# Rescheduling the router's LayerNorm transpose, logits and position steps across the PE, ScalarE and VectorE streams of the attention group loop

A Trainium2 kernel in raw Bass, reviewed for correctness before it was run.

## The reference

~~~python
import numpy as np
import jax
import jax.numpy as jnp
def _softmax(x, axis=-1):
    return jax.nn.softmax(x, axis=axis)
def _gelu(x):
    return jax.nn.gelu(x, approximate=True)
def _silu(x):
    return jax.nn.silu(x)
def _sigmoid(x):
    return jax.nn.sigmoid(x)
def _layernorm(x, axis=-1, eps=1e-05):
    m = jnp.mean(x, axis=axis, keepdims=True)
    v = jnp.var(x, axis=axis, keepdims=True)
    return (x - m) / jnp.sqrt(v + eps)
def _scatter_add(tgt, idx, src, axis=0):
    return tgt.at[idx].add(src)
def _segment_sum(src, seg, n):
    return jax.ops.segment_sum(src, seg, n)
kernel_name = 'mk_xattn_ffn_d1_seqx_r8_1c531d'
def setup_inputs(seed: int=0):
    np.random.seed(seed)
    _w = jnp.asarray
    def _rec_inputs():
        import jax
        import jax.numpy as jnp
        _rk = jax.random.key(seed)
        x = -0.0002928 + 1 * jax.random.normal(jax.random.fold_in(_rk, 1), (32, 128, 128), jnp.float32)
        _lenS = 128 - jax.random.randint(jax.random.fold_in(_rk, 7), (32,), 0, max(1, 128 // 4) + 1, jnp.int32)
        _lenS2 = 128 - jax.random.randint(jax.random.fold_in(_rk, 8), (32,), 0, max(1, 128 // 4) + 1, jnp.int32)
        _ctx_1024P = jax.random.normal(jax.random.fold_in(_rk, 11), (32, 16, 128), jnp.float32)
        _ctx_1024c = jax.random.dirichlet(jax.random.fold_in(_rk, 511), 0.3 * jnp.ones((16,), jnp.float32), (32, 128))
        _ctx_1024t = jnp.einsum('bsk,bkd->bsd', _ctx_1024c, _ctx_1024P)
        _ctx_1024t = _ctx_1024t * jax.lax.rsqrt(jnp.mean(jnp.square(_ctx_1024t)) + 1e-12) * 0.953939
        ctx_1024 = -1.39393e-06 + 0.999914 * (_ctx_1024t + 0.3 * jax.random.normal(jax.random.fold_in(_rk, 611), (32, 128, 128), jnp.float32))
        return (x, ctx_1024)
    x, ctx_1024 = _rec_inputs()
    def _L0_xattn_setup():
        import jax, jax.numpy as jnp
        import numpy as np
        import math
        HIDDEN = 128
        HEADS = 16
        HEAD = HIDDEN // HEADS
        SCALE_BASE = 512.0
        def _gammas(heads):
            return 1.0 - jnp.exp(jnp.linspace(math.log(1.0 / 32.0), math.log(1.0 / 512.0), heads))
        def _xpos(x, downscale):
            S, d = (x.shape[2], x.shape[3])
            half = d // 2
            base_scale = (jnp.arange(0, d, 2, dtype=jnp.float32) + 0.4 * d) / (1.4 * d)
            pos = jnp.arange(S, dtype=jnp.float32)
            scale = base_scale[None, :] ** (pos / SCALE_BASE)[:, None]
            if downscale:
                scale = 1.0 / scale
            inv_freq = 1.0 / 10000.0 ** (jnp.arange(half, dtype=jnp.float32) / half)
            sinusoid = pos[:, None] * inv_freq[None, :]
            sin = jnp.repeat(jnp.sin(sinusoid) * scale, 2, axis=-1)
            cos = jnp.repeat(jnp.cos(sinusoid) * scale, 2, axis=-1)
            x1 = x[..., ::2]
            x2 = x[..., 1::2]
            rot = jnp.stack([-x2, x1], axis=-1).reshape(x.shape)
            return x * cos + rot * sin
        def _decay_mask(S, gammas):
            n = jnp.arange(S)[:, None]
            m = jnp.arange(S)[None, :]
            diff = (n - m).astype(jnp.float32)
            mask = n >= m
            pw = jnp.maximum(diff, 0.0)[None, :, :]
            return jnp.where(mask[None, :, :], gammas[:, None, None] ** pw, 0.0)
        def retention_forward(Q, K, V):
            B, S, _ = Q.shape
            def split(x, hd):
                return x.reshape(B, S, HEADS, hd).transpose(0, 2, 1, 3)
            q = _xpos(split(Q, HEAD), downscale=False)
            k = _xpos(split(K, HEAD), downscale=True)
            v = split(V, HEAD)
            D = _decay_mask(S, _gammas(HEADS).astype(Q.dtype))
            scores = jnp.einsum('bhsd,bhtd->bhst', q, k) * D[None]
            out = jnp.einsum('bhst,bhtd->bhsd', scores, v)
            return out.transpose(0, 2, 1, 3).reshape(B, S, HEADS * HEAD)
        key = jax.random.key(seed)
        kq, kk, kv = jax.random.split(key, 3)
        B, S = (2, 256)
        return {'Q': jax.random.normal(kq, (B, S, HIDDEN), dtype=jnp.float32), 'K': jax.random.normal(kk, (B, S, HIDDEN), dtype=jnp.float32), 'V': jax.random.normal(kv, (B, S, HIDDEN), dtype=jnp.float32)}
    _L0_xattn_all = _L0_xattn_setup()
    _L0_xattn_in = {k: v for k, v in _L0_xattn_all.items() if k in ()}
    del _L0_xattn_all
    def _L0_ffn_setup():
        import jax, jax.numpy as jnp
        import numpy as np
        TOPK = 2
        EPS = 1e-06
        key = jax.random.key(seed)
        ks = jax.random.split(key, 8)
        b, t, d, h, n = (2, 128, 128, 256, 16)
        x = jax.random.normal(ks[0], (b, t, d), dtype=jnp.float32)
        router_w = jax.random.normal(ks[1], (n, d), dtype=jnp.float32) * (1.0 / np.sqrt(d))
        router_bias = jnp.zeros((n,), dtype=jnp.float32)
        bank_mag = jax.random.normal(ks[2], (n, d, h), dtype=jnp.float32) * (1.0 / np.sqrt(d))
        bank_freq = jax.random.uniform(ks[3], (n, d, h), dtype=jnp.float32, minval=0.5, maxval=2.0) * (1.0 / np.sqrt(d))
        bank_phase = jax.random.uniform(ks[4], (n, h), dtype=jnp.float32, minval=-0.3, maxval=0.3)
        bank_down = jax.random.normal(ks[5], (n, h, d), dtype=jnp.float32) * (1.0 / np.sqrt(h))
        norm_w = jnp.ones((d,), dtype=jnp.float32)
        return {'x': x, 'router_w': router_w, 'router_bias': router_bias, 'bank_mag': bank_mag, 'bank_freq': bank_freq, 'bank_phase': bank_phase, 'bank_down': bank_down, 'norm_w': norm_w}
    _L0_ffn_all = _L0_ffn_setup()
    _L0_ffn_in = {k: v for k, v in _L0_ffn_all.items() if k in ('router_w', 'router_bias', 'bank_mag', 'bank_freq', 'bank_phase', 'bank_down', 'norm_w')}
    del _L0_ffn_all
    return {'x': x, 'ctx_1024': ctx_1024, 'L0_ffn_router_w': _L0_ffn_in['router_w'], 'L0_ffn_router_bias': _L0_ffn_in['router_bias'], 'L0_ffn_bank_mag': _L0_ffn_in['bank_mag'], 'L0_ffn_bank_freq': _L0_ffn_in['bank_freq'], 'L0_ffn_bank_phase': _L0_ffn_in['bank_phase'], 'L0_ffn_bank_down': _L0_ffn_in['bank_down'], 'L0_ffn_norm_w': _L0_ffn_in['norm_w']}
def reference(x, ctx_1024, L0_ffn_router_w, L0_ffn_router_bias, L0_ffn_bank_mag, L0_ffn_bank_freq, L0_ffn_bank_phase, L0_ffn_bank_down, L0_ffn_norm_w):
    import jax
    import jax.numpy as jnp
    def _L0_xattn_ref(Q, K, V):
        import jax, jax.numpy as jnp
        import numpy as np
        import math
        HIDDEN = 128
        HEADS = 16
        HEAD = HIDDEN // HEADS
        SCALE_BASE = 512.0
        def _gammas(heads):
            return 1.0 - jnp.exp(jnp.linspace(math.log(1.0 / 32.0), math.log(1.0 / 512.0), heads))
        def _xpos(x, downscale):
            S, d = (x.shape[2], x.shape[3])
            half = d // 2
            base_scale = (jnp.arange(0, d, 2, dtype=jnp.float32) + 0.4 * d) / (1.4 * d)
            pos = jnp.arange(S, dtype=jnp.float32)
            scale = base_scale[None, :] ** (pos / SCALE_BASE)[:, None]
            if downscale:
                scale = 1.0 / scale
            inv_freq = 1.0 / 10000.0 ** (jnp.arange(half, dtype=jnp.float32) / half)
            sinusoid = pos[:, None] * inv_freq[None, :]
            sin = jnp.repeat(jnp.sin(sinusoid) * scale, 2, axis=-1)
            cos = jnp.repeat(jnp.cos(sinusoid) * scale, 2, axis=-1)
            x1 = x[..., ::2]
            x2 = x[..., 1::2]
            rot = jnp.stack([-x2, x1], axis=-1).reshape(x.shape)
            return x * cos + rot * sin
        def _decay_mask(S, gammas):
            n = jnp.arange(S)[:, None]
            m = jnp.arange(S)[None, :]
            diff = (n - m).astype(jnp.float32)
            mask = n >= m
            pw = jnp.maximum(diff, 0.0)[None, :, :]
            return jnp.where(mask[None, :, :], gammas[:, None, None] ** pw, 0.0)
        def retention_forward(Q, K, V):
            B, S, _ = Q.shape
            def split(x, hd):
                return x.reshape(B, S, HEADS, hd).transpose(0, 2, 1, 3)
            q = _xpos(split(Q, HEAD), downscale=False)
            k = _xpos(split(K, HEAD), downscale=True)
            v = split(V, HEAD)
            D = _decay_mask(S, _gammas(HEADS).astype(Q.dtype))
            scores = jnp.einsum('bhsd,bhtd->bhst', q, k) * D[None]
            out = jnp.einsum('bhst,bhtd->bhsd', scores, v)
            return out.transpose(0, 2, 1, 3).reshape(B, S, HEADS * HEAD)
        return retention_forward(Q, K, V)
    def _L0_ffn_ref(x, router_w, router_bias, bank_mag, bank_freq, bank_phase, bank_down, norm_w):
        import jax, jax.numpy as jnp
        import numpy as np
        TOPK = 2
        EPS = 1e-06
        b, t, d = x.shape
        scores = jnp.einsum('btd,nd->btn', x, router_w) + router_bias
        topv, topi = jax.lax.top_k(scores, TOPK)
        weights = jax.nn.softmax(topv, axis=-1)
        fx = x.reshape(b * t, d)
        mag = jnp.einsum('td,ndh->tnh', fx, bank_mag)
        freq = jnp.einsum('td,ndh->tnh', fx, bank_freq)
        hidden = jnp.tanh(mag) * jnp.cos(jax.nn.softplus(freq) + 0.1 + bank_phase[None, :, :])
        out_all = jnp.einsum('tnh,nhd->tnd', hidden, bank_down)
        ti = topi.reshape(b * t, TOPK)
        sel = jnp.take_along_axis(out_all, ti[:, :, None], axis=1)
        out = jnp.einsum('tkd,tk->td', sel, weights.reshape(b * t, TOPK)).reshape(b, t, d)
        out = out * jax.lax.rsqrt(jnp.mean(out * out, axis=-1, keepdims=True) + EPS) * norm_w
        return out
    x = x + _L0_xattn_ref(_layernorm(x, axis=-1), ctx_1024, ctx_1024)
    x = x + _L0_ffn_ref(_layernorm(x, axis=-1), L0_ffn_router_w, L0_ffn_router_bias, L0_ffn_bank_mag, L0_ffn_bank_freq, L0_ffn_bank_phase, L0_ffn_bank_down, L0_ffn_norm_w)
    return x
_drawn_inputs = setup_inputs
def setup_inputs(seed=0):
    import zlib
    import numpy as np
    out = dict(_drawn_inputs(seed))
    spreads = {'L0_ffn_router_bias': (0.0, 0.8), 'L0_ffn_norm_w': (1.0, 0.6)}
    factors = {'L0_ffn_router_w': 3.021,
     'L0_ffn_bank_mag': 2.84,
     'L0_ffn_bank_freq': 8.0,
     'L0_ffn_bank_phase': 8.0,
     'L0_ffn_bank_down': 2.848}
    for name, (base, spread) in spreads.items():
        noise = np.random.default_rng([zlib.crc32(name.encode()), seed]).standard_normal(out[name].shape)
        drawn = base * np.exp(spread * noise) if base else spread * noise
        out[name] = jnp.asarray(drawn.astype(out[name].dtype))
    for name, factor in factors.items():
        out[name] = (out[name] * factor).astype(out[name].dtype)
    return out
~~~

## The kernel before

This version passed the check below.

Parts that the change does not touch are left out, as marked.

~~~python
from contextlib import ExitStack
import numpy as np
import concourse.bass as bass
from concourse import mybir
F32 = mybir.dt.float32
BF16 = mybir.dt.bfloat16
I32 = mybir.dt.int32
U32 = mybir.dt.uint32
ALU = mybir.AluOpType
ACT = mybir.ActivationFunctionType
AX = mybir.AxisListType
P = 128
B = 32
HEADS = 16
HEAD = P // HEADS
JH = 4
CHUNKS = 4
CHUNK = P // CHUNKS
GRP = 4
NG = B // GRP
E = 16
H = 256
K = 2
TOK = B * P
ROW = 132
REG = TOK + P
NULL_ROW = E * REG
NT = TOK * K // P + E
TG = 8
PAIRS = TG // 2
NTG = NT // TG
ZEROED = 10
DROP = 1 << 20
LN_EPS, RMS_EPS = 1e-5, 1e-6
TWO_PI = 2 * np.pi
MAGIC = 1.5 * 2.0 ** 23
C_CQ, C_SQ, C_CK, C_SK, C_CAUSAL, C_IDENT, C_BEFORE, C_ONES, C_HEAD, C_SELECT = (P * i for i in range(10))
C_IOTA = 10 * P
C_BASE = C_IOTA + E
C_TILE = C_BASE + E
C_END = C_TILE + NT
# ... lines 42 to 69 left out
def wait(eng, sem, value):
    if not isinstance(value, int) or value > 0:
        eng.wait_ge(sem, value)
def build(nc, x, ctx_in, router_w, router_bias, bank_mag, bank_freq, bank_phase, bank_down, norm_w,
          consts, rows_of, out):
    xg = nc.dram_tensor("routed_rows", (NULL_ROW + P, ROW), F32).ap()
    yg = nc.dram_tensor("expert_outputs", (K * TOK, P), F32).ap()
# ... lines 77 to 80 left out
    with ExitStack() as st:
        def sb(name, cols, dt=F32, parts=P):
            return st.enter_context(nc.sbuf_tensor(name, [parts, cols], dt))
        def sem(name):
            return st.enter_context(nc.semaphore(name))
# ... lines 86 to 144 left out
        ps = st.enter_context(nc.psum_tensor("ps", [P, 8, 512], F32))
        SC, P_STATE = [ps[:, i, :] for i in range(2)], ps[:, 2, 0:3 * P]
        PQ, PK = ps[:, 4, :], ps[:, 5, :]
        P_OT, P_X2 = ps[:, 6, 0:P], ps[:, 6, :]
        P_O, P_LG, P_POS, P_CNT = ps[:, 7, 0:P], ps[:, 7, P:P + GRP * E], ps[:, 7, 256:256 + GRP * E], ps[:, 7, 384:384 + E]
        P_XT, P_HT, P_DOWN = [ps[:, 4, 0:2 * P], ps[:, 7, 0:2 * P]], ps[:, 5, :], ps[:, 6, 0:2 * P]
        identity = cst[:, C_IDENT:C_IDENT + P]
        names = """waited consts_in x_in ctx_in w_in freq_in freq_scaled small_in phase_in tables_ready pow_ready zero_ready rw_turned rw_copied
            ln1_stats ln1_mv ln1_var ln1_rstd ln1_shift ln2_stats ln2_mv ln2_var ln2_rstd ln2_shift
            xn_done q_mul q_exp k_mul k_exp q_turned k_turned q_copied k_copied v_exp v_before
            state_sum state_done
            scores_done masked_done av_done ot_copied o_turned x2_done
            xln_done xln_turned xln_copied logits_done
            lg_done max_done maxi_done ixf_done oh_done sel_done pos_done posb_done prod_done slf_done slot_done
            row_copied row_id msum_done macc_done macc_copied rows_scattered v12_done
# ... lines 160 to 168 left out
        def wait_apart(eng, *counts):
            for c, v in counts:
                if not isinstance(v, int) or v > 0:
                    eng.wait_ge(c, v)
                    eng.sem_inc(s["waited"], 1)
# ... lines 174 to 189 left out
        def groups_loop(eng, body):
# ... lines 191 to 194 left out
            for G in range(NG - 1, NG + 2):
                body(G)
        def is_in(G, lo, hi):
            return not isinstance(G, int) or lo <= G < hi
        def tiles_loop(eng, body):
            for T in range(4):
# ... lines 201 to 206 left out
        def table(eng, t, T, max_val):
            _, values = nc.values_load_multi_w_load_instructions(
                t[0:1, bass.ds(T * TG, TG)], engines=[eng.engine], min_val=0, max_val=max_val,
                skip_runtime_bounds_check_because="the table is made of sums of counts, and capped where it is written")
            return values
        def results_loop(eng, body):
            body(0, 0)
# ... lines 214 to 219 left out
        def t_in(T, lo, hi):
            return not isinstance(T, int) or lo <= T < hi
        block = st.enter_context(nc.Block())
        @block.sync
        def _(sp):
# ... lines 225 to 250 left out
            def tiles(T, par):
                if not t_in(T, 0, NTG):
                    return
                wait_apart(sp, (s["idx_copied"], T - 1), (s["xt_turned"], PAIRS * (T - 1)))
# ... lines 255 to 259 left out
            def load_outputs(g, par):
                if not t_in(g, 0, NG):
                    return
                wait_apart(sp, (o12_in[par], 16 * (g - par)))
# ... lines 264 to 273 left out
        def _(pe):
            pe.wait_ge(s["consts_in"], 16)
            pe.wait_ge(s["small_in"], 64)
            pe.transpose(P_LG[:, 0:E], rw[:, :], identity[0:E, 0:E]).then_inc(s["rw_turned"], 1)
            def turn_qk(m, par):
                pe.wait_ge(s["q_exp"], m + 1)
                wait(pe, s["q_copied"], m)
# ... lines 281 to 284 left out
                wait(pe, s["k_copied"], m)
                for g in range(4):
                    mm = pe.transpose(PK[:, g * P:(g + 1) * P], kexp[par][:, g * P:(g + 1) * P], identity)
                mm.then_inc(s["k_turned"], 1)
                pe.wait_ge(s["v_before"], 3 * m + 3)
                wait(pe, s["state_done"], m)
                for g in range(4):
                    mm = pe.matmul(ps[32 * g:32 * g + 32, 2, 0:3 * P], kexp[par][:, g * (P + 32):g * (P + 32) + 32],
                                   before_v[par], start=True, stop=True)
                mm.then_inc(s["state_sum"], 1)
            def scores(n, i):
                par = i % 2
                pe.wait_ge(s["q_copied"], n + 1)
                pe.wait_ge(s["k_copied"], n + 1)
                wait(pe, s["masked_done"], n - 1)
                for g in range(4):
                    for c in range(CHUNKS):
                        rows = slice(c * CHUNK, (c + 1) * CHUNK)
                        mm = pe.matmul(SC[par][rows, g * P:(g + 1) * P],
                                       kT[par][:, g * P + c * CHUNK:g * P + (c + 1) * CHUNK],
                                       qT[i].rearrange("p (j s) -> p j s", j=JH)[:, :, rows], start=True, stop=True)
                mm.then_inc(s["scores_done"], 1)
            def values(n, par, turned_groups):
                pe.wait_ge(s["masked_done"], n + 1)
                pe.wait_ge(s["v_exp"], 4 * n + 4)
                wait(pe, s["ot_copied"], n)
                wait(pe, s["xln_copied"], turned_groups)
                for j in range(JH):
                    for g in range(4):
                        h = slice((4 * g + j) * 32, (4 * g + j + 1) * 32)
                        mm = pe.matmul(P_OT[32 * g:32 * g + 32, j * CHUNK:(j + 1) * CHUNK], vexp[par][:, h], sm[par][:, h],
                                       start=True, stop=True)
                mm.then_inc(s["av_done"], 1)
            def outputs(n, i, lg_groups, pos_groups):
                pe.wait_ge(s["ot_copied"], n + 1)
                pe.wait_ge(s["state_done"], n + 1)
                wait(pe, s["x2_done"], n)
                wait(pe, s["lg_done"], lg_groups)
                wait(pe, s["posb_done"], pos_groups)
                for j in range(JH):
                    for c in range(1, CHUNKS):
                        pe.matmul(head_view(P_O[c * CHUNK:(c + 1) * CHUNK, :])[:, j],
                                  qT[i][:, j * P + c * CHUNK:j * P + (c + 1) * CHUNK],
                                  head_view(state[i][:, (c - 1) * P:c * P])[:, j], start=True, stop=False)
                    for c in range(CHUNKS):
                        mm = pe.matmul(head_view(P_O[c * CHUNK:(c + 1) * CHUNK, :])[:, j], oT[:, j * CHUNK:(j + 1) * CHUNK],
                                       cst[:, C_SELECT + c * CHUNK:C_SELECT + (c + 1) * CHUNK], start=(c == 0), stop=True)
                mm.then_inc(s["o_turned"], 1)
            def turn_xln(R):
                pe.wait_ge(s["xln_done"], GRP * R + GRP)
                wait(pe, s["ot_copied"], GRP * R + 6 if not isinstance(R, int) else min(GRP * R + 6, B))
                for b in range(GRP):
                    mm = pe.transpose(P_X2[:, b * P:(b + 1) * P], xln[:, b * P:(b + 1) * P], identity)
                mm.then_inc(s["xln_turned"], 1)
            def logits(R):
                pe.wait_ge(s["xln_copied"], R + 1)
                pe.wait_ge(s["x2_done"], GRP * R + 6 if not isinstance(R, int) else min(GRP * R + 6, B))
                for b in range(GRP):
                    mm = pe.matmul(P_LG[:, b * E:(b + 1) * E], xlnT[:, b * P:(b + 1) * P], rwT[:, :], start=True, stop=True)
                mm.then_inc(s["logits_done"], 1)
            def positions(R):
                pe.wait_ge(s["sel_done"], R + 1)
                pe.wait_ge(s["macc_copied"], R + 1)
                pe.wait_ge(s["x2_done"], GRP * R + 8 if not isinstance(R, int) else min(GRP * R + 8, B))
                pe.matmul(P_POS, before_b[:, :], msel[:, :], start=True, stop=False)
                for b in range(GRP - 1):
                    pe.matmul(P_POS[:, (b + 1) * E:].rearrange("p (b e) -> p b e", e=E), ones_b[:, :],
                              msel[:, b * E:(b + 1) * E].unsqueeze(1).to_broadcast([P, GRP - 1 - b, E]), start=False, stop=False)
                pe.matmul(P_POS.rearrange("p (b e) -> p b e", e=E), ones_b[:, :],
                          macc_b[:, :].unsqueeze(1).to_broadcast([P, GRP, E]), start=False, stop=True).then_inc(s["pos_done"], 1)
            pe.wait_ge(s["rw_copied"], 1)
            turn_qk(0, 0)
            def body(G):
                for i in range(GRP):
                    n = GRP * G + i
                    if is_in(G, 0, NG):
                        scores(n, i)
                    if i == 3 and is_in(G, 1, NG + 1):
                        turn_xln(G - 1)
                    if is_in(G, 0, NG) and not (isinstance(G, int) and n + 1 >= B):
                        turn_qk(n + 1, (i + 1) % 2)
                    if not isinstance(G, int) or 0 <= n - 2 < B:
                        outputs(n - 2, (i - 2) % 4, G - 1, G - 1 if i >= 2 else G - 2)
                    if not isinstance(G, int) or 0 <= n - 1 < B:
                        values(n - 1, (i + 1) % 2, G if i == 3 else G - 1)
                    if i == 3 and is_in(G, 1, NG + 1):
                        logits(G - 1)
                    if i == 1 and is_in(G, 2, NG + 2):
                        positions(G - 2)
            groups_loop(pe, body)
            pe.wait_ge(s["macc_copied"], NG + 1)
            pe.matmul(P_CNT, ones_b[:, :], macc_b[:, :], start=True, stop=True).then_inc(s["cnt_done"], 1)
            pe.wait_ge(s["w_in"], 32)
            pe.wait_ge(s["freq_scaled"], 1)
            pe.wait_ge(s["tab_ready"], 1)
            def turn_x(T, par, p):
                m = PAIRS * T + p
                wait(pe, s["xt_copied"], m - 1)
                for i in range(2):
                    t = 2 * p + i
                    mm = pe.transpose(P_XT[p % 2][:, i * P:(i + 1) * P], xt[par][:, t * ROW:t * ROW + P], identity)
                mm.then_inc(s["xt_turned"], 1)
            def turn_h(m, q):
                pe.wait_ge(s["hid_done"], m + 1)
                wait(pe, s["h_copied"], m)
                for c in range(4):
                    mm = pe.transpose(P_HT[:, c * P:(c + 1) * P], hb[q][:, c * P:(c + 1) * P], identity)
                mm.then_inc(s["h_turned"], 1)
            def mag_freq(m, q, experts):
                wait(pe, s["tanh_done"], m - 1)
                wait(pe, s["abs_done"], m - 1)
                wait(pe, s["relu_done"], 2 * (m - 1))
                pe.wait_ge(s["xt_copied"], m + 1)
                for i, e in enumerate(experts):
                    for c in range(2):
                        mm = pe.matmul(ps[:, 2 * q + c, i * H:(i + 1) * H], xtT[q][:, i * P:(i + 1) * P],
                                       wmf[:, bass.ds(e * (2 * H) + c * H, H)], start=True, stop=True)
                mm.then_inc(s["mf_done"], 1)
            def down(m, q, experts):
                pe.wait_ge(s["h_copied"], m + 1)
                wait(pe, s["o_copied"], m)
                for i, e in enumerate(experts):
                    for c in range(2):
                        mm = pe.matmul(P_DOWN[:, i * P:(i + 1) * P], hT[q][:, (2 * i + c) * P:(2 * i + c + 1) * P],
                                       wdn[:, bass.ds(e * (2 * P) + c * P, P)], start=(c == 0), stop=(c == 1))
                mm.then_inc(s["down_done"], 1)
            def tiles(T, par):
                first, last = t_in(T, 0, NTG), t_in(T, 2, NTG + 2)
                if first:
                    new = table(pe, te_i, T, E - 1)
                    pe.wait_ge(xt_in[par], 64 * (T - par) + 128)
                    turn_x(T, par, 0)
                for p in range(PAIRS):
                    q = p % 2
                    if first and p + 1 < PAIRS:
                        turn_x(T, par, p + 1)
                    if first:
                        mag_freq(PAIRS * T + p, q, new[2 * p:2 * p + 2])
                    if last and p == 0:
                        old = table(pe, te_i, T - 2, E - 1)
                    if last:
# ... lines 426 to 432 left out
        def _(act):
# ... lines 434 to 438 left out
                wait(act, s["scores_done"], m - 1)
                act.copy(qT[i][:, :], PQ).then_inc(s["q_copied"], 1)
                act.wait_ge(s["k_turned"], m + 1)
                act.copy(kT[par][:, :], PK).then_inc(s["k_copied"], 1)
            def expand_v(m, g, par):
                wait_apart(act, (s["ctx_in"], 16 * g + 16), (s["av_done"], m - 1))
                for c in range(CHUNKS):
                    rows = slice(c * CHUNK, (c + 1) * CHUNK)
                    act.copy(vexp[par][rows, :].rearrange("p (h c d) -> p h c d", c=CHUNKS, d=HEAD)[:, :, c, :],
                             batch(ca, m)[rows, :].rearrange("p (h d) -> p h d", d=HEAD)).then_inc(s["v_exp"], 1)
            def earlier_v(m, g, par):
                wait_apart(act, (s["ctx_in"], 16 * g + 16), (s["state_sum"], m - 1))
                for c in range(1, CHUNKS):
                    act.copy(before_v[par][0:c * CHUNK, (c - 1) * P:c * P],
                             batch(ca, m)[0:c * CHUNK, :]).then_inc(s["v_before"], 1)
            def normalise_q(m, g, i):
                if i == 0:
                    act.wait_ge(s["ln1_shift"], g + 1)
                wait(act, s["q_mul"], 2 * (m - 1))
                act.activation(xn[i % 2][:, :], batch(xa, m), ACT.Identity, scale=rstd1[:, bass.ds(m, 1)],
                               bias=shift1[:, bass.ds(m, 1)]).then_inc(s["xn_done"], 1)
            def normalise(R):
                act.wait_ge(s["ln2_shift"], R + 1)
                wait(act, s["row_copied"], K * R)
                for b in range(GRP):
                    n = GRP * R + b
                    act.activation(xln[:, b * P:(b + 1) * P], batch(xa, n), ACT.Identity, scale=rstd2[:, bass.ds(n, 1)],
                                   bias=shift2[:, bass.ds(n, 1)]).then_inc(s["xln_done"], 1)
            def copy_rows(R):
                wait(act, s["rows_scattered"], 16 * GRP * K * R)
                act.wait_ge(s["xln_done"], GRP * R + GRP)
                rows = rowb[:, :].rearrange("p (b k w) -> p b k w", b=GRP, k=K)
                for k in range(K):
                    act.copy(rows[:, :, k, 0:P], xln[:, :].rearrange("p (b f) -> p b f", b=GRP)).then_inc(s["row_copied"], 1)
            act.wait_ge(s["zero_ready"], ZEROED)
            for i in range(2):
                earlier_v(i, 0, i)
                normalise_q(i, 0, i)
            take_qk(0, 0)
            expand_v(0, 0, 0)
            def body(G):
                for i in range(GRP):
                    n = GRP * G + i
                    more = is_in(G, 0, NG) and not (isinstance(G, int) and n + 1 >= B)
                    if is_in(G, 0, NG) and not (isinstance(G, int) and n + 2 >= B):
                        normalise_q(n + 2, G + (i + 2) // GRP, (i + 2) % GRP)
                    if i == 1 and is_in(G, 2, NG + 2):
                        copy_rows(G - 2)
                    if more:
                        take_qk(n + 1, (i + 1) % 4)
                    if i == 3 and is_in(G, 1, NG + 1):
                        act.wait_ge(s["xln_turned"], G)
                        wait(act, s["logits_done"], G - 1)
                        act.copy(xlnT[:, :], P_X2).then_inc(s["xln_copied"], 1)
                    if not isinstance(G, int) or 0 <= n - 1 < B:
                        act.wait_ge(s["av_done"], n)
                        wait(act, s["o_turned"], n - 1)
                        act.copy(oT[:, :], P_OT).then_inc(s["ot_copied"], 1)
                    if more:
                        expand_v(n + 1, G + (i + 1) // GRP, (i + 1) % 2)
                    if is_in(G, 0, NG) and not (isinstance(G, int) and n + 2 >= B):
                        earlier_v(n + 2, G + (i + 2) // GRP, i % 2)
                    if i == 2 and is_in(G, 1, NG + 1):
                        normalise(G - 1)
            groups_loop(act, body)
            act.wait_ge(s["freq_in"], 16)
            freqs = wmf[:, :].rearrange("d (e m h) -> d e m h", e=E, m=2)[:, :, 1, :]
            act.activation(freqs, freqs, ACT.Copy, scale=float(1 / TWO_PI)).then_inc(s["freq_scaled"], 1)
            act.wait_ge(s["phase_in"], 16)
            act.activation(phase[:, :], phase[:, :], ACT.Copy, scale=float(1 / TWO_PI),
                           bias=float((0.1 + np.pi / 2) / TWO_PI)).then_inc(s["phase_ready"], 1)
            act.wait_ge(s["wdiff"], 1)
            act.activation(wtmp[:, :], wtmp[:, :], ACT.Exp).then_inc(s["wexp"], 1)
            def sine(T, par, p):
                m = PAIRS * T + p
                cols = slice(p * 2 * H, (p + 1) * 2 * H)
                act.wait_ge(s["theta_done"], m + 1)
                act.activation(rr[par][:, cols], rr[par][:, cols], ACT.Sin, scale=float(-TWO_PI)).then_inc(s["sin_done"], 1)
            def take_outputs(T, p):
                act.wait_ge(s["down_done"], PAIRS * T + p + 1)
                wait(act, o_scattered[p], 32 * T)
                act.copy(ob[:, 2 * p * P:(2 * p + 2) * P], P_DOWN).then_inc(s["o_copied"], 1)
            def tiles(T, par):
                act.preload_act_table_set("silu_and_others")
                for p in range(PAIRS):
                    q = p % 2
                    if p >= 2 and t_in(T, 1, NTG + 1):
                        sine(T - 1, 1 - par, p - 2)
                    if p < 2 and t_in(T, 2, NTG + 2):
                        sine(T - 2, par, p + 2)
                    if t_in(T, 2, NTG + 2):
                        act.wait_ge(s["h_turned"], PAIRS * (T - 2) + p + 1)
                        wait(act, s["down_done"], PAIRS * (T - 2) + p - 1)
                        act.copy(hT[q][:, :], P_HT).then_inc(s["h_copied"], 1)
                    if t_in(T, 0, NTG):
                        act.wait_ge(s["mf_done"], PAIRS * T + p + 1)
                        wait(act, s["hid_done"], PAIRS * (T - 2) + p + 1)
                        act.activation(th[par][:, p * 2 * H:(p + 1) * 2 * H], ps[:, 2 * q, :], ACT.Tanh).then_inc(s["tanh_done"], 1)
                    if p and t_in(T, 2, NTG + 2):
                        take_outputs(T - 2, p - 1)
                if t_in(T, 0, NTG):
                    act.preload_act_table_set("natural_log_exp_and_others")
                    act.wait_ge(s["abs_done"], PAIRS * T + PAIRS)
# ... lines 542 to 562 left out
        def _(dve):
# ... lines 564 to 617 left out
            def add_attention(n):
                dve.wait_ge(s["o_turned"], n + 1)
                dve.tensor_tensor(batch(xa, n), batch(xa, n), P_O, ALU.add).then_inc(s["x2_done"], 1)
            def stats2(R):
                dve.wait_ge(s["x2_done"], GRP * R + GRP)
                stats(lambda b: batch(xa, GRP * R + b), st2, mv2, ve2, ["ln2_stats", "ln2_mv", "ln2_var"], R)
            lg3 = lg[:, :].rearrange("p (b e) -> p b e", b=GRP)
            oh4 = oh[:, :].rearrange("p (b k e) -> p b k e", b=GRP, k=K)
            msel3 = msel[:, :].rearrange("p (b e) -> p b e", b=GRP)
            posb3 = posb[:, :].rearrange("p (b e) -> p b e", b=GRP)
            mx3 = mx8[:, :].rearrange("p (b r) -> p b r", b=GRP)
            mi3 = mi8[:, :].rearrange("p (b r) -> p b r", b=GRP)
            iota = cst[:, C_IOTA:C_IOTA + E].unsqueeze(1).unsqueeze(1)
            base = cst[:, C_BASE:C_BASE + E].unsqueeze(1)
            def take_logits(R):
                dve.wait_ge(s["logits_done"], R + 1)
                dve.tensor_tensor(lg3, P_LG.rearrange("p (b e) -> p b e", b=GRP),
                                  rbias[:, :].unsqueeze(1).to_broadcast([P, GRP, E]), ALU.add).then_inc(s["lg_done"], 1)
            def choose(R):
                wait_apart(dve, (s["lg_done"], R + 1))
                for b in range(GRP):
                    dve.max(mx3[:, b, :], lg3[:, b, :]).then_inc(s["max_done"], 1)
                for b in range(GRP):
                    wait_apart(dve, (s["max_done"], GRP * R + b + 1))
                    dve.max_index(mi3[:, b, :], mx3[:, b, :], lg3[:, b, :]).then_inc(s["maxi_done"], 1)
                dve.wait_ge(s["maxi_done"], GRP * R + GRP)
                dve.tensor_copy(ixf[:, :].rearrange("p (b k) -> p b k", k=K), mi3[:, :, 0:K]).then_inc(s["ixf_done"], 1)
                dve.tensor_copy(batch(v12, R, GRP * K).rearrange("p (b k) -> p b k", k=K), mx3[:, :, 0:K]).then_inc(s["v12_done"], 1)
                dve.wait_ge(s["ixf_done"], R + 1)
                dve.tensor_tensor(oh4, iota.to_broadcast([P, GRP, K, E]),
                                  ixf[:, :].rearrange("p (b k) -> p b k", k=K).unsqueeze(3).to_broadcast([P, GRP, K, E]),
                                  ALU.is_equal).then_inc(s["oh_done"], 1)
                dve.wait_ge(s["oh_done"], R + 1)
                dve.tensor_tensor(msel3, oh4[:, :, 0, :], oh4[:, :, 1, :], ALU.add).then_inc(s["sel_done"], 1)
            def take_positions(R):
                dve.wait_ge(s["pos_done"], R + 1)
                dve.tensor_tensor(posb3, P_POS.rearrange("p (b e) -> p b e", b=GRP), base.to_broadcast([P, GRP, E]),
                                  ALU.add).then_inc(s["posb_done"], 1)
            def place(R):
                dve.tensor_reduce(msum[:, :], msel3.rearrange("p b e -> p e b"), AX.X, ALU.add).then_inc(s["msum_done"], 1)
                dve.wait_ge(s["posb_done"], R + 1)
                dve.tensor_tensor(prod[:, :].rearrange("p (b k e) -> p b k e", b=GRP, k=K), oh4,
                                  posb3.unsqueeze(2).to_broadcast([P, GRP, K, E]), ALU.mult).then_inc(s["prod_done"], 1)
                dve.wait_ge(s["msum_done"], R + 1)
                dve.wait_ge(s["macc_done"], R + 1)
                dve.tensor_tensor(macc[:, :], macc[:, :], msum[:, :], ALU.add).then_inc(s["macc_done"], 1)
                dve.wait_ge(s["prod_done"], R + 1)
                dve.tensor_reduce(slf[:, :], prod[:, :].rearrange("p (c e) -> p c e", e=E), AX.X, ALU.add).then_inc(s["slf_done"], 1)
                dve.wait_ge(s["macc_done"], R + 2)
                dve.tensor_copy(macc_b[:, :], macc[:, :]).then_inc(s["macc_copied"], 1)
                dve.wait_ge(s["slf_done"], R + 1)
                wait(dve, s["rows_scattered"], 16 * GRP * K * R)
                dve.tensor_copy(sli[:, :], slf[:, :]).then_inc(s["slot_done"], 1)
                dve.tensor_copy(rowb[:, :].rearrange("p (c w) -> p c w", w=ROW)[:, :, P].bitcast(I32),
                                batch(rowid, R, GRP * K)).then_inc(s["row_id"], 1)
            take_state(0, 0)
            def body(G):
                for i in range(GRP):
                    n = GRP * G + i
                    if i == 0 and is_in(G, 2, NG + 2):
                        take_logits(G - 2)
                    if i == 2 and is_in(G, 2, NG + 2):
                        take_positions(G - 2)
                    if i == 2 and is_in(G, 0, NG - 1):
                        shift_1(G + 1)
                    if is_in(G, 0, NG):
                        mask(n, i % 2)
                        if not (isinstance(G, int) and n + 2 >= B):
                            rotate_q(n + 2, i)
                        if not (isinstance(G, int) and n + 1 >= B):
                            take_state(n + 1, (i + 1) % 4)
                    if i == 2 and is_in(G, 1, NG + 1):
                        shift_2(G - 1)
                    if not isinstance(G, int) or 0 <= n - 2 < B:
                        add_attention(n - 2)
                    if i == 0 and is_in(G, 2, NG + 2):
                        choose(G - 2)
                    if i == 1:
                        if is_in(G, 0, NG - 1):
                            stats1(G + 1)
                        if is_in(G, 1, NG + 1):
                            stats2(G - 1)
                    if i == 2 and is_in(G, 2, NG + 2):
                        place(G - 2)
            groups_loop(dve, body)
            done = [0]
            def step(ins):
                done[0] += 1
                ins.then_inc(s["tab"], 1)
                dve.wait_ge(s["tab"], done[0])
            dve.wait_ge(s["cnt_done"], 1)
            step(dve.tensor_copy(cnt[:, :], P_CNT))
            step(dve.tensor_tensor(fill_f[:, :], cnt[:, :], cst[:, C_BASE:C_BASE + E], ALU.add))
            step(dve.tensor_copy(fill_i[:, :], fill_f[:, :]))
            step(dve.tensor_scalar(cnt[:, :], cnt[:, :], float(P - 1), None, ALU.add))
            step(dve.tensor_copy(cnt_i[:, :], cnt[:, :]))
            step(dve.tensor_scalar(nt_i[:, :], cnt_i[:, :], 7, None, ALU.logical_shift_right))
            step(dve.tensor_copy(ntf[:, :], nt_i[:, :]))
            step(dve.tensor_tensor_scan(tend[:, :], ntf[:, :], zero16[:, :], 0.0, ALU.add, ALU.add))
            g1 = ge[0:1, :].rearrange("o (t e) -> o t e", e=E)
            step(dve.tensor_tensor(g1, cst[0:1, C_TILE:C_TILE + NT].unsqueeze(2).to_broadcast([1, NT, E]),
                                   tend[0:1, :].unsqueeze(1).to_broadcast([1, NT, E]), ALU.is_ge))
            step(dve.tensor_reduce(te[0:1, :], g1, AX.X, ALU.add))
            step(dve.tensor_tensor(g1, g1, ntf[0:1, :].unsqueeze(1).to_broadcast([1, NT, E]), ALU.mult))
            step(dve.tensor_reduce(ts_[0:1, :], g1, AX.X, ALU.add))
            step(dve.tensor_tensor(ts_[0:1, :], cst[0:1, C_TILE:C_TILE + NT], ts_[0:1, :], ALU.subtract))
            step(dve.tensor_scalar(ts_[0:1, :], ts_[0:1, :], float(P), None, ALU.mult))
            step(dve.scalar_tensor_tensor(out=tb[0:1, :], in0=te[0:1, :], scalar=float(REG), in1=ts_[0:1, :],
                                          op0=ALU.mult, op1=ALU.add))
            step(dve.tensor_scalar(tb[0:1, :], tb[0:1, :], float(NULL_ROW), None, ALU.min))
            step(dve.tensor_copy(tb_i[0:1, :], tb[0:1, :]))
            step(dve.tensor_scalar(te[0:1, :], te[0:1, :], float(E - 1), None, ALU.min))
            dve.tensor_copy(te_i[0:1, :], te[0:1, :]).then_inc(s["tab_ready"], 1)
            v3 = v12[:, :].rearrange("p (b k) -> p b k", k=K)
            dve.wait_ge(s["v12_done"], NG)
            dve.tensor_tensor(wtmp[:, :], v3[:, :, 1], v3[:, :, 0], ALU.subtract).then_inc(s["wdiff"], 1)
            dve.wait_ge(s["wexp"], 1)
            step(dve.tensor_scalar(wk[:, B:2 * B], wtmp[:, :], 1.0, None, ALU.add))
            step(dve.reciprocal(wk[:, 0:B], wk[:, B:2 * B]))
            dve.tensor_tensor(wk[:, B:2 * B], wtmp[:, :], wk[:, 0:B], ALU.mult).then_inc(s["wk_done"], 1)
            dve.wait_ge(s["phase_ready"], 1)
            dve.wait_ge(s["tab_ready"], 1)
            def hidden(m, par, p):
                cols = slice(p * 2 * H, (p + 1) * 2 * H)
                dve.wait_ge(s["sin_done"], m + 1)
                wait(dve, s["h_turned"], m - 1)
                dve.tensor_tensor(hb[p % 2][:, :], th[par][:, cols], rr[par][:, cols], ALU.mult).then_inc(s["hid_done"], 1)
            def whole_turns_off(T, par, p):
                cols = slice(p * 2 * H, (p + 1) * 2 * H)
# ... lines 747 to 754 left out
            def tiles(T, par):
# ... lines 756 to 761 left out
                for p in range(PAIRS):
                    q = p % 2
                    cols = slice(p * 2 * H, (p + 1) * 2 * H)
                    if first and p + 1 < PAIRS:
                        take_x(PAIRS * T + p + 1, 1 - q)
                    if last and p + 1 < PAIRS:
                        hidden(PAIRS * (T - 2) + p + 1, par, p + 1)
                    if first:
# ... lines 770 to 780 left out
                    if middle:
                        dve.wait_ge(s["ln_done"], T)
                        dve.wait_ge(s["relu_done"], 2 * (PAIRS * (T - 1) + p) + 2)
                        dve.scalar_tensor_tensor(out=rr[1 - par][:, cols], in0=ex[1 - par][:, cols],
                                                 scalar=float(1 / TWO_PI), in1=rr[1 - par][:, cols],
                                                 op0=ALU.mult, op1=ALU.add).then_inc(s["theta_sum"], 1)
                    if p and middle:
                        whole_turns_off(T - 1, 1 - par, p - 1)
                    if not p and last:
                        whole_turns_off(T - 2, par, PAIRS - 1)
            tiles_loop(dve, tiles)
# ... lines 792 to 812 left out
        def _(pool):
# ... lines 814 to 841 left out
            def body(G):
                for i in range(GRP):
                    n = GRP * G + i
                    if is_in(G, 0, NG) and not (isinstance(G, int) and n + 2 >= B):
                        rotate_k(n + 2, G + (i + 2) // GRP, i % 2)
                    if i == 1:
                        if is_in(G, 0, NG - 1):
                            root(s["ln1_var"], s["ln1_rstd"], batch(rstd1, G + 1, GRP), ve1[:, :], G + 1)
                        if is_in(G, 1, NG + 1):
                            root(s["ln2_var"], s["ln2_rstd"], batch(rstd2, G - 1, GRP), ve2[:, :], G - 1)
                    if is_in(G, 2, NG + 2):
                        if i == 2:
                            scatter(G - 2, 0, 4)
# ... lines 855 to 863 left out
            def tiles(T, par):
                for p in range(PAIRS):
                    if t_in(T, 1, NTG + 1):
                        m = PAIRS * (T - 1) + p
                        wait_apart(pool, (s["theta_sum"], m + 1), (s["theta_done"], m - 1))
                        pool.tensor_scalar(turn[p % 2][:, :], rr[1 - par][:, p * 2 * H:(p + 1) * 2 * H], 1.0, float(MAGIC),
                                           ALU.mult, ALU.add).then_inc(s["turns_done"], 1)
                    if p and t_in(T, 2, NTG + 2):
                        scatter_outputs(T - 2, par, p - 1)
                if t_in(T, 2, NTG + 2):
# ... lines 874 to 887 left out
_INS = ["x", "ctx_1024", "L0_ffn_router_w", "L0_ffn_router_bias", "L0_ffn_bank_mag", "L0_ffn_bank_freq",
        "L0_ffn_bank_phase", "L0_ffn_bank_down", "L0_ffn_norm_w"]
def kernel(**inputs):
# ... lines 891 to 895 left out
    arrays, args = {}, []
    values = [(name, _np.ascontiguousarray(inputs[name])) for name in _INS]
    values += [("consts", constants()), ("rows_of", output_rows())]
    for name, a in values:
        arrays[f"in_{name}"] = a
        args.append(nc.dram_tensor(f"in_{name}", a.shape, _mybir.dt.from_np(a.dtype), kind="ExternalInput").ap())
    args.append(nc.dram_tensor("out_0", (B, P, P), _mybir.dt.float32, kind="ExternalOutput").ap())
# ... lines 903 to 906 left out
~~~

## The change

The change moves the router work of each four-batch group later in the pipelined group loop, so that the PE puts attention work for the current batches first and spends less time waiting. `turn_xln` now follows `values` at the fourth step. The copy to `xlnT` and `logits` move to the first step of the next group, and `take_logits` with `choose` move to its second step. `positions` moves to the third step, just ahead of `outputs`. The semaphore thresholds `GRP * R + 7` and the group counts passed to `outputs` and `values` are adjusted to the new order.

~~~diff
--- before.py
+++ after.py
@@ -331,15 +331,15 @@
                                        cst[:, C_SELECT + c * CHUNK:C_SELECT + (c + 1) * CHUNK], start=(c == 0), stop=True)
                 mm.then_inc(s["o_turned"], 1)
             def turn_xln(R):
                 pe.wait_ge(s["xln_done"], GRP * R + GRP)
-                wait(pe, s["ot_copied"], GRP * R + 6 if not isinstance(R, int) else min(GRP * R + 6, B))
+                wait(pe, s["ot_copied"], GRP * R + 7 if not isinstance(R, int) else min(GRP * R + 7, B))
                 for b in range(GRP):
                     mm = pe.transpose(P_X2[:, b * P:(b + 1) * P], xln[:, b * P:(b + 1) * P], identity)
                 mm.then_inc(s["xln_turned"], 1)
             def logits(R):
                 pe.wait_ge(s["xln_copied"], R + 1)
-                pe.wait_ge(s["x2_done"], GRP * R + 6 if not isinstance(R, int) else min(GRP * R + 6, B))
+                pe.wait_ge(s["x2_done"], GRP * R + 7 if not isinstance(R, int) else min(GRP * R + 7, B))
                 for b in range(GRP):
                     mm = pe.matmul(P_LG[:, b * E:(b + 1) * E], xlnT[:, b * P:(b + 1) * P], rwT[:, :], start=True, stop=True)
                 mm.then_inc(s["logits_done"], 1)
             def positions(R):
@@ -358,20 +358,20 @@
                 for i in range(GRP):
                     n = GRP * G + i
                     if is_in(G, 0, NG):
                         scores(n, i)
+                    if is_in(G, 0, NG) and not (isinstance(G, int) and n + 1 >= B):
+                        turn_qk(n + 1, (i + 1) % 2)
+                    if i == 2 and is_in(G, 2, NG + 2):
+                        positions(G - 2)
+                    if not isinstance(G, int) or 0 <= n - 2 < B:
+                        outputs(n - 2, (i - 2) % 4, G - 1 if i >= 1 else G - 2, G - 1 if i >= 2 else G - 2)
+                    if not isinstance(G, int) or 0 <= n - 1 < B:
+                        values(n - 1, (i + 1) % 2, G - 1)
                     if i == 3 and is_in(G, 1, NG + 1):
                         turn_xln(G - 1)
-                    if is_in(G, 0, NG) and not (isinstance(G, int) and n + 1 >= B):
-                        turn_qk(n + 1, (i + 1) % 2)
-                    if not isinstance(G, int) or 0 <= n - 2 < B:
-                        outputs(n - 2, (i - 2) % 4, G - 1, G - 1 if i >= 2 else G - 2)
-                    if not isinstance(G, int) or 0 <= n - 1 < B:
-                        values(n - 1, (i + 1) % 2, G if i == 3 else G - 1)
-                    if i == 3 and is_in(G, 1, NG + 1):
-                        logits(G - 1)
-                    if i == 1 and is_in(G, 2, NG + 2):
-                        positions(G - 2)
+                    if i == 0 and is_in(G, 2, NG + 2):
+                        logits(G - 2)
             groups_loop(pe, body)
             pe.wait_ge(s["macc_copied"], NG + 1)
             pe.matmul(P_CNT, ones_b[:, :], macc_b[:, :], start=True, stop=True).then_inc(s["cnt_done"], 1)
             pe.wait_ge(s["w_in"], 32)
@@ -485,11 +485,11 @@
                     if i == 1 and is_in(G, 2, NG + 2):
                         copy_rows(G - 2)
                     if more:
                         take_qk(n + 1, (i + 1) % 4)
-                    if i == 3 and is_in(G, 1, NG + 1):
-                        act.wait_ge(s["xln_turned"], G)
-                        wait(act, s["logits_done"], G - 1)
+                    if i == 0 and is_in(G, 2, NG + 2):
+                        act.wait_ge(s["xln_turned"], G - 1)
+                        wait(act, s["logits_done"], G - 2)
                         act.copy(xlnT[:, :], P_X2).then_inc(s["xln_copied"], 1)
                     if not isinstance(G, int) or 0 <= n - 1 < B:
                         act.wait_ge(s["av_done"], n)
                         wait(act, s["o_turned"], n - 1)
@@ -673,27 +673,26 @@
             take_state(0, 0)
             def body(G):
                 for i in range(GRP):
                     n = GRP * G + i
-                    if i == 0 and is_in(G, 2, NG + 2):
-                        take_logits(G - 2)
-                    if i == 2 and is_in(G, 2, NG + 2):
-                        take_positions(G - 2)
                     if i == 2 and is_in(G, 0, NG - 1):
                         shift_1(G + 1)
                     if is_in(G, 0, NG):
                         mask(n, i % 2)
                         if not (isinstance(G, int) and n + 2 >= B):
                             rotate_q(n + 2, i)
                         if not (isinstance(G, int) and n + 1 >= B):
                             take_state(n + 1, (i + 1) % 4)
+                    if i == 2 and is_in(G, 2, NG + 2):
+                        take_positions(G - 2)
                     if i == 2 and is_in(G, 1, NG + 1):
                         shift_2(G - 1)
                     if not isinstance(G, int) or 0 <= n - 2 < B:
                         add_attention(n - 2)
-                    if i == 0 and is_in(G, 2, NG + 2):
-                        choose(G - 2)
                     if i == 1:
+                        if is_in(G, 2, NG + 2):
+                            take_logits(G - 2)
+                            choose(G - 2)
                         if is_in(G, 0, NG - 1):
                             stats1(G + 1)
                         if is_in(G, 1, NG + 1):
                             stats2(G - 1)
~~~

## The check

The check is the build for the chip, then a run in the instruction-level simulator with its race detector on. The run must end, and the outputs must be finite and agree with the reference within bounds. The ways it can end:

A. it passes
B. a data race: two accesses to the same memory (SBUF, PSUM or DRAM) that nothing orders, a PSUM bank conflict among them
C. a semaphore race: a wait that different increments can meet, or an increment or clear that is not ordered with a wait and can change what the wait sees
D. deadlock or hang: instructions wait on each other for ever, whether the build finds the cycle, the simulator stops, or the run times out
E. NaN or inf turns up in an output or on the way
F. wrong values: finite, but they differ from the reference by more than the check allows
G. a read of memory that was never written or still holds another tile's data, or an access out of bounds
H. the build refuses the kernel: no space, an operand or instruction that the hardware rules do not allow, or a check of the builder such as low-precision accumulation
I. the chip stops the program with an error

## The review, before the run

**Scope.** Two PSUM banks are shared. Bank 6 holds `P_OT` and `P_X2`. Bank 7 holds `P_O`, `P_LG`, `P_POS` and `P_CNT`. PE writes both; ScalarE reads bank 6 and VectorE reads bank 7. The Trainium skill's "PSUM — Partial Sum Buffer" page says two engines on one bank and quadrant collide even at disjoint columns, so every bank 7 write needs all earlier bank 7 reads finished.

**Bank 6, `turn_xln(R)` against the `P_OT` copy.** It runs at G = R+1, i = 3, after `values(4R+6)`. The copy of that result makes `ot_copied` equal 4R+7, which is the new threshold. For R = 7 it is capped at 32. Safe.

**Bank 6, `values` against the `P_X2` copy.** `turn_xln(G-2)` is issued at (G-1, 3). The next `values`, at (G, 0), waits for `xln_copied >= G-1`. ScalarE does that copy at (G, 0), ahead of its own `av_done` wait. No cycle.

**`xlnT`.** ScalarE waits for `logits_done >= G-2` before overwriting it, and `logits` waits for `xln_copied >= R+1`. Safe.

**Bank 7, `logits(R)` at (R+2, 0).** The preceding `outputs(4R+6)` is read by `add_attention`, which brings `x2_done` to 4R+7, the new threshold. Reads of `P_POS` are covered by the `posb_done` wait in `outputs`. In the tail, `logits(7)` is ordered through `shift_2(7)`, which VectorE issues after `take_positions(6)`. The old version relied on the same order.

**Bank 7, `positions(G-2)` at (G, 2).** It waits for `sel_done`, `macc_copied` and `x2_done >= 4G`. Then `outputs(4G)` waits for `posb_done >= G-1`. VectorE runs `take_positions(G-2)` before `add_attention(4G)` in that step, so this pair is acyclic.

**Bank 7, `P_LG` at step i = 1.** This is the place that deserves the least trust. PE now calls

`outputs(n - 2, (i - 2) % 4, G - 1 if i >= 1 else G - 2, ...)`

so at i = 1 it executes `wait(pe, s["lg_done"], lg_groups)` with G-1. Only `take_logits(R)` raises `lg_done`, once per group. `choose(R)` waiting for R+1 confirms that there is no initial credit. The wait therefore needs `take_logits(G-2)`.

VectorE now places that call inside `if i == 1:`, after `add_attention(n - 2)`. `add_attention` begins with `dve.wait_ge(s["o_turned"], n + 1)`.

With G = 2, i = 1, n = 9:
- PE enters `outputs(7)` and waits for `lg_done >= 1`. It has raised `o_turned` seven times, for batches 0 to 6.
- VectorE enters `add_attention(7)` and waits for `o_turned >= 8`, which only `outputs(7)` supplies.
- `take_logits(0)`, the first increment of `lg_done`, stands behind that wait in VectorE's stream.

Each engine waits on the other. In the old order `take_logits(G-2)` stood at the head of VectorE step (G, 0), ahead of `add_attention`, with its logits produced at (G-1, 3), so the same G-1 count was reachable.

**Is the point reached?** Before it, `outputs(6)` at (2, 0) waits only for `lg_done >= 0`. `turn_xln(0)` has its `ot_copied >= 7` from ScalarE step (1, 3). `logits(0)` gets `x2_done >= 7` from `add_attention(6)` at (2, 0). Nothing blocks sooner, and no unordered access to banks 6 or 7 turned up on the way.

**What would close it.** Either pass G-2 at i = 1 (`i >= 2`) or call `take_logits` before `add_attention`. With `i >= 2`, `take_logits` is still safe, because `add_attention(7)` has already waited for the PE write to finish and the next `outputs` carries the wait.

**Shapes, dtypes, numerics.** No operand, view or arithmetic changed, and no new storage is read.

Chances: A 3%, B 2%, C 1%, D 92%, E 0.5%, F 0.5%, G 0.5%, H 0.3%, I 0.2%.

Forecast: D

## The result

The version deadlocked.

~~~text
DeadlockException: Deadlock detected!
simulate(): machine quiescent with 5 timeline(s) still parked — deadlock:
  core 0 I-1457: parked on SemWait { wait: SyncWait { sync_type: semaphore, id: 147, ant_name: Some("lg_done"), wait_mode: sem_ge_reg, wait_value: None, wait_reg: Some("PE_tmp_1381") }, receive_overhead_ns: 12 }
  core 0 I-4579: parked on SemWait { wait: SyncWait { sync_type: semaphore, id: 139, ant_name: Some("av_done"), wait_mode: sem_ge_reg, wait_value: None, wait_reg: Some("Activation_tmp_4463") }, receive_overhead_ns: 4 }
  core 0 I-8680: parked on SemWait { wait: SyncWait { sync_type: semaphore, id: 141, ant_name: Some("o_turned"), wait_mode: sem_ge_reg, wait_value: None, wait_reg: Some("DVE_tmp_5741") }, receive_overhead_ns: 11 }
  core 0 I-8787: parked on SemWait { wait: SyncWait { sync_type: semaphore, id: 116, ant_name: Some("ln1_var"), wait_mode: sem_ge_reg, wait_value: None, wait_reg: Some("Pool_tmp_7646") }, receive_overhead_ns: 8 }
  core 0 I-96: parked on SemWait { wait: SyncWait { sync_type: semaphore, id: 166, ant_name: Some("tab"), wait_mode: sem_ge_imm, wait_value: Some(3), wait_reg: None }, receive_overhead_ns: 0 }
  Core 0: PE waits for DVE, DVE waits for PE.
  The program has branches, so an instruction said to be still to come may never run.
  Core 0: PE is stuck at I-1457 (EventSemaphore, just before kernel.py:326): lg_done (Sem147) is 0 and must be >= 1. DVE I-5806 (TensorTensor, kernel.py:634) would add 1, but comes 3 instructions after I-8680, where DVE is stuck; 3 more instructions would add to it.
  Core 0: DVE is stuck at I-8680 (FusedRegOps, just before kernel.py:620): o_turned (Sem141) is 7 and must be >= 8. PE I-1373 (Matmult, kernel.py:330) adds 1 on each pass of its loop, and PE is stuck in that loop at I-1457; 9 more instructions would add to it.
  Core 0: ACT is stuck at I-4579 (EventSemaphore, just before kernel.py:496): av_done (Sem139) is 8 and must be >= 9. PE I-1399 (Matmult, kernel.py:315) adds 1 on each pass of its loop, and PE is stuck in that loop at I-1457; 8 more instructions would add to it.
  Core 0: PL is stuck at I-8787 (FusedRegOps, just before kernel.py:820): ln1_var (Sem116) is 3 and must be >= 4. DVE I-5908 (TensorScalarPtr, kernel.py:582) would add 1, but comes 44 instructions after I-8680, where DVE is stuck.
  Core 0: SP is stuck at I-96 (RegisterMove, just before kernel.py:208): tab (Sem166) is 0 and must be >= 3. DVE I-6270 (TensorCopy, kernel.py:708) would add 1, but comes 242 instructions after I-8680, where DVE is stuck; 19 more instructions would add to it.
~~~

## The repair

A later version passed the same check. Against the failing version:

~~~diff
--- before.py
+++ after.py
@@ -676,27 +676,28 @@
                     n = GRP * G + i
                     if i == 2 and is_in(G, 0, NG - 1):
                         shift_1(G + 1)
                     if is_in(G, 0, NG):
                         mask(n, i % 2)
                         if not (isinstance(G, int) and n + 2 >= B):
                             rotate_q(n + 2, i)
                         if not (isinstance(G, int) and n + 1 >= B):
                             take_state(n + 1, (i + 1) % 4)
+                    if i == 1 and is_in(G, 2, NG + 2):
+                        take_logits(G - 2)
                     if i == 2 and is_in(G, 2, NG + 2):
                         take_positions(G - 2)
                     if i == 2 and is_in(G, 1, NG + 1):
                         shift_2(G - 1)
                     if not isinstance(G, int) or 0 <= n - 2 < B:
                         add_attention(n - 2)
                     if i == 1:
                         if is_in(G, 2, NG + 2):
-                            take_logits(G - 2)
                             choose(G - 2)
                         if is_in(G, 0, NG - 1):
                             stats1(G + 1)
                         if is_in(G, 1, NG + 1):
                             stats2(G - 1)
                     if i == 2 and is_in(G, 2, NG + 2):
                         place(G - 2)
             groups_loop(dve, body)
             done = [0]
~~~

## Which parts matter

Each of these was run through the same check:

- only the part of the repair at lines 685 to 685 (from `if i == 2 and is_in(G, 2, NG + 2):`) of the failing version: failed with a data race ("RaceCondition: Single-core race (core 0) / READ(lg) without proper synchronization with prior op WRITE(lg) which is DVE instruction #117, but this READ is only synchronized with DVE instructions through #115. / Prior Instruction I-5808 : DVE TensorTensor wait:S[logits_done]>=R[DVE_tmp_5795] out=[dt.float32@lg_set:[[64, 128], [1, 64]]] in=[dt.float32@ps_set+3712:[[4096, 128], [1, 64]], dt.float32@rbias_set:[[16, 128], [0, 4], [1, 16]]] op=AluOpType.add  update:S[lg_done]++1")
- only the part of the repair at lines 693 to 693 (from `take_logits(G - 2)`) of the failing version: deadlocked, as before

## Why

**The fault.** Two lines of the change disagree about where `lg_done` is raised relative to the `outputs` and `add_attention` pair of step i = 1. On PE the call became

`outputs(n - 2, (i - 2) % 4, G - 1 if i >= 1 else G - 2, G - 1 if i >= 2 else G - 2)`

so at i = 1 `wait(pe, s["lg_done"], lg_groups)` asks for G-1, as it did before the change; only the count at i = 0 was lowered. On VectorE `take_logits(G - 2)`, the only code that raises `lg_done`, moved behind `add_attention(n - 2)` in the same step.

**Code order at G = 2, i = 1, n = 9.**
- PE: `outputs(7)` waits for `lg_done >= 1`, then issues the matmuls that raise `o_turned` to 8.
- VectorE: `add_attention(7)` waits for `o_turned >= 8`; after it comes `take_logits(0)`, which would raise `lg_done` to 1.

Each engine's increment stands behind its own wait. PE waits for VectorE and VectorE for PE.

The tool's numbers match. It reports "lg_done (Sem147) is 0 and must be >= 1" and "o_turned (Sem141) is 7 and must be >= 8". The missing increment, I-5806 at kernel.py:634, "comes 3 instructions after I-8680, where DVE is stuck". The seven increments of `o_turned` are batches 0 to 6, which fixes the trip as n = 9.

The other three engines are downstream. ScalarE wants `av_done >= 9`, from `values(8)`, which follows `outputs(7)` on PE. Pool wants `ln1_var >= 4` and the sync engine wants `tab >= 3`; the tool places both increments on VectorE after I-8680.

In the passing version `take_logits(G-2)` headed VectorE's step (G, 0), and its logits were issued at (G-1, 3), so the count G-1 was reachable.

**The repair.** It moves `take_logits(G - 2)` ahead of `add_attention(n - 2)` at i = 1. `take_logits` then needs only `logits_done >= G-1`, and PE issues `logits(G - 2)` at (G, 0), before `outputs` at (G, 1). The increment comes before the wait that used to block it. This is a cure: PE's wait on `lg_done` stays, so `P_O` is still written only after the read of `P_LG` in the same bank 7.

Both parts of the repair are needed, and the runs of parts decide it.
- Adding the early call alone replaced the deadlock with a race on `lg`. There `take_logits` runs twice per group. `choose(R)` waits for `lg_done >= R + 1`, which the first call already meets, so its read is not ordered after the second write. Reaching that read means VectorE had passed `add_attention(7)`, so the early call does break the cycle.
- Removing the late call alone deadlocked as before, because `lg_done` is then never raised.

The thresholds `GRP * R + 7`, the moved `turn_xln`, the `xlnT` copy and the moved `positions` have no part in the fault; the repair leaves them alone.

**Not settled.** Keeping `take_logits` late and passing G-2 at i = 1 (`i >= 2`) would also open the cycle on paper; it was not run. No run shows whether the new schedule is faster.

## On a chip

A chip would hang as well: the cycle follows from program order and semaphore counts alone, and no timing lets either engine move first. This rests on the code and on the Trainium skill's page "Trainium Architecture — The Big Picture", which says the engines run their own instruction streams and synchronise only through semaphores. No run on a chip is shown.

## The review in hindsight

The review forecast D and gave the exact cycle. The deciding step was to put numbers on one trip, "With G = 2, i = 1, n = 9", and write both engines' streams for that step in code order. Its values, `lg_done >= 1` on PE and `o_turned >= 8` on VectorE after seven increments, are the ones the tool printed. It also checked that `choose(R)` waiting for R+1 leaves no initial credit on `lg_done`, and that nothing blocks earlier.

Its second suggestion, calling `take_logits` before `add_attention`, is what the repair does.

There is one small flaw, in the argument for the other suggestion: "the next `outputs` carries the wait". At (G, 2) PE issues `positions(G - 2)` before `outputs`, and `positions` writes `P_POS` in bank 7 first. What protects the read of `P_LG` there is `pe.wait_ge(s["sel_done"], R + 1)`, since `sel_done` is raised by `choose`, which follows `take_logits`. The conclusion stands by reading, but that variant was not run.

## What to carry to other kernels

When a reschedule moves an increment in one engine's stream, take each wait on it in another's stream, whether or not its count changed, write both streams in order for the first trip where the wait is non-zero, and check that the increment it needs does not stand behind a wait which that same wait blocks. When two engines hand a bank back and forth inside one step, the order of the two calls on the reading engine counts as much as the thresholds. Move such a call rather than repeating it: a second call raises the same semaphore again, and a reader that waits for one increment per group no longer waits for the last write.
